# A change to a kernel

A Trainium2 kernel in raw Bass. Each change is traced through the code before it is run; then its result is given, and at the end why.

## The inputs

From the reference program:

~~~python
kernel_name = 'mk_xattn_ffn_d2_seqx_r8_df4a0a'
~~~

The reference program's inputs, by name, type and shape:

~~~text
x: float32 [64, 64, 128]
ctx_768: float32 [64, 64, 96]
mask_BxS_bf1: bool [64, 64]
mask_BxS2_bf1: bool [64, 64]
L0_xattn_Wq: float32 [128, 128]
L0_xattn_Wk: float32 [96, 128]
L0_xattn_Wv: float32 [96, 128]
L0_xattn_W_film_in: float32 [128, 256]
L0_xattn_b_film_in: float32 [256]
L0_xattn_W_film_out: float32 [128, 256]
L0_xattn_b_film_out: float32 [256]
L0_xattn_g_norm_in: float32 [128]
L0_xattn_b_norm_in: float32 [128]
L0_xattn_g_norm_out: float32 [128]
L0_xattn_b_norm_out: float32 [128]
L0_xattn_g_ffn: float32 [128]
L0_xattn_b_ffn: float32 [128]
L0_xattn_W1: float32 [128, 512]
L0_xattn_b1: float32 [512]
L0_xattn_W2: float32 [512, 128]
L0_xattn_b2: float32 [128]
L0_xattn_log_dt: float32 [128]
L0_xattn_A_re: float32 [128, 64]
L0_xattn_A_im: float32 [128, 64]
L0_xattn_C_re: float32 [128, 64]
L0_xattn_C_im: float32 [128, 64]
L0_xattn_D_skip: float32 [128]
L0_xattn_mod_gate: float32 []
L0_ffn_rw1: float32 [128, 512]
L0_ffn_rb1: float32 [512]
L0_ffn_rw2: float32 [512, 8]
L0_ffn_rb2: float32 [8]
L0_ffn_ew1: float32 [8, 128, 512]
L0_ffn_eb1: float32 [8, 512]
L0_ffn_ew2: float32 [8, 512, 128]
L0_ffn_eb2: float32 [8, 128]
L1_xattn_Wq: float32 [128, 128]
L1_xattn_bq: float32 [128]
L1_xattn_Wk: float32 [96, 128]
L1_xattn_bk: float32 [128]
L1_xattn_Wv: float32 [96, 128]
L1_xattn_bv: float32 [128]
L1_xattn_Wo: float32 [128, 128]
L1_xattn_bo: float32 [128]
L1_xattn_scale: float32 [1]
L1_ffn_Wg: float32 [8, 128]
L1_ffn_W1: float32 [8, 256, 128]
L1_ffn_b1: float32 [8, 256]
L1_ffn_A1: float32 [8, 16, 128]
L1_ffn_B1: float32 [8, 256, 16]
L1_ffn_W2: float32 [8, 128, 256]
L1_ffn_b2: float32 [8, 128]
L1_ffn_A2: float32 [8, 16, 256]
L1_ffn_B2: float32 [8, 128, 16]
L1_ffn_W3: float32 [8, 256, 128]
L1_ffn_b3: float32 [8, 256]
L1_ffn_A3: float32 [8, 16, 128]
L1_ffn_B3: float32 [8, 256, 16]
~~~

## The kernel

This version passes the check below. Parts that the changes do not touch are left out, as marked.

~~~python
from contextlib import ExitStack
import numpy as np
import concourse.bass as bass
from concourse import mybir
F32 = mybir.dt.float32
U8 = mybir.dt.uint8
I32 = mybir.dt.int32
U32 = mybir.dt.uint32
F32R = mybir.dt.float32r
ALU = mybir.AluOpType
ACT = mybir.ActivationFunctionType
AX = mybir.AxisListType
P = 128
B, T, D = 64, 64, 128
DC = 96
NT = B * T // P
TB = 4
NBLK = NT // TB
# ... lines 19 to 23 left out
NE = 8
# ... lines 25 to 27 left out
STILE = 256
NTILE = 2 * B * T // STILE + NE - 1
SROWS = (NE - 1) * B * T + NTILE * STILE
SPARE = 2 * B * T
ROW = D + 2
# ... lines 33 to 47 left out
    def did(self, ins):
        ins.then_inc(self.sem, 1)
        self.n += 1
    def wait(self):
        self.eng.wait_ge(self.sem, self.n)
    def then(self, ins):
        self.did(ins)
        self.wait()
# ... lines 56 to 66 left out
    def did(self, ins):
        ins.then_inc(self.sem, 1)
        self.n += 1
        return self.n
    def wait(self, n):
        self.eng.wait_ge(self.sem, n)
class Chip:
    def __init__(self, nc, ctx):
        self.nc, self.ctx = nc, ctx
        self.own, self.before = [], []
    def sb(self, name, shape, dt=F32, ctx=None):
        return (ctx or self.ctx).enter_context(self.nc.sbuf_tensor(name, shape, dt))
    def ps(self, name, shape, ctx, dt=F32):
        return ctx.enter_context(self.nc.psum_tensor(name, shape, dt))
    def sem(self, name):
        self.own.append(self.nc.alloc_semaphore(name=name))
        return self.own[-1]
    def end_phase(self, by=None):
# ... lines 85 to 88 left out
        self.own, self.before = [], self.own
class Tile:
    def __init__(self, t, k, j, fixed):
        self.t, self.k, self.j, self.fixed = t, k, j, fixed
    def by(self, d):
        q = self.j + d
        return Tile(self.t + d, self.k + q // 2, q % 2, self.fixed)
    def real(self):
        return not self.fixed or 0 <= self.t < NT
# ... lines 98 to 105 left out
def march(slot, first, last):
    for t in range(first, last):
        slot(Tile(t, t // 2, t % 2, True))
def after(eng, sem, n):
    if not isinstance(n, int) or n > 0:
        eng.wait_ge(sem, n)
def wide(ap, shape):
    return ap.to_broadcast(shape)
# ... lines 114 to 122 left out
    step.then(pool.tensor_scalar(v, w["mv"][:, :, 1], EPS, None, ALU.add))
    n = v.shape[1]
    pool.tensor_tensor(r, v, w["half"][:, 0:n], ALU.pow).then_inc(done, 1)
def normalise_block(dve, out, src, w):
    for k in range(TB):
        m = dve.tensor_scalar(out[:, k, :], src[:, k, :], w["mv"][:, k, 0:1], w["rstd"][:, k:k + 1], ALU.subtract, ALU.mult)
    return m
class Fold:
    NC = HE // P
    DEPTH = 3
    def __init__(self, C, A, G, ctx):
        self.A, self.G = A, G
        NC = self.NC
# ... lines 136 to 150 left out
    def sync(self, sp):
        A, NC = self.A, self.NC
        def part(dst, src):
            sp.dma_start(dst, src).then_inc(self.s["factors"], 16)
            self.factors += 16
# ... lines 156 to 178 left out
    def turn(self, pe, e):
        after(pe, self.s["bt2_sb"], 1)
        after(pe, self.s["bt_sb"], e)
        pe.transpose(self.pst[:, 2, :], self.br[:, e, :], self.G.ident[:]).then_inc(self.s["bt"], 1)
    def product(self, pe, e):
        b, j, NC, ident = e % self.DEPTH, e % 2, self.NC, self.G.ident
# ... lines 185 to 203 left out
    def keep_turned(self, act, e):
        act.wait_ge(self.s["bt"], e + 1)
        after(act, self.s["w1"], e - 1)
        act.activation(self.bt[e % 2][:], self.pst[:, 2, :], ACT.Copy).then_inc(self.s["bt_sb"], 1)
    def keep_weights(self, act, e):
        G = self.G
# ... lines 210 to 229 left out
        st = C.sb("st", [P, NT, 6], ctx=ctx)
        w = {n: C.sb("w_" + n, [P, NT] + k, ctx=ctx) for n, k in (("mv", [2]), ("v", []), ("a", []), ("rstd", []))}
        shift = C.sb("shift", [P, NT], ctx=ctx)
        w2 = {"mv": C.sb("w_mv2", [P, NT, 2], ctx=ctx), "v": C.sb("w_v2", [P, NT], ctx=ctx), "a": w["a"], "rstd": G.rstd2, "half": G.half}
# ... lines 234 to 287 left out
                step = Steps(pool, s["step"])
# ... lines 289 to 291 left out
                step.then(pool.tensor_tensor(shift[:], w["mv"][:, :, 0], w["rstd"][:], ALU.mult))
                pool.tensor_scalar(shift[:], shift[:], -1.0, None, ALU.mult).then_inc(s["shift"], 1)
                var2 = w2["mv"][:, :, 1]
                step.then(pool.tensor_tensor(var2, w["rstd"][:], w["rstd"][:], ALU.mult))
                step.then(pool.tensor_tensor(var2, var2, w["mv"][:, :, 1], ALU.mult))
# ... lines 297 to 461 left out
        xf, cf = two("xf", [D, P]), two("cf", [DC, P])
# ... lines 463 to 469 left out
        pss = [C.ps(f"pss{j}", [P, 512], ctx) for j in range(2)]
# ... lines 471 to 728 left out
        ln = [{n: C.sb(f"comb_{n}{j}", [P, TB] + k, ctx=ctx) for n, k in (("st", [6]), ("mv", [2]), ("v", []), ("rstd", []))} | {"half": G.half}
              for j in range(2)]
# ... lines 731 to 734 left out
        def tiles(b):
            return slice(b * TB, (b + 1) * TB)
# ... lines 737 to 791 left out
    full = [P, NT, NE]
    e, idx = w["e"], w["idx"]
    for k in range(2):
        oh = w["oh"][k]
# ... lines 796 to 810 left out
         "oh": [C.sb(tag + f"oh{k}", [P, NT, NE], ctx=ctx) for k in range(2)],
         "p": C.sb(tag + "p", [P, 2, NT], ctx=ctx)}
    return w
def first_mlp_and_router(nc, C, A, G):
# ... lines 815 to 817 left out
    with ExitStack() as ctx:
# ... lines 819 to 823 left out
        xs, xf, xf1 = two("mlp_xs", [P, TB, D]), two("mlp_xf", [D, TB * P]), two("rt_xf", [D, TB * P])
        hs, rs = two("mlp_hs", [P, NH, TB * P]), two("rt_rs", [P, NH, TB * P])
        nb = C.sb("mlp_nb", [P, TB, D], ctx=ctx)
        st = [{n: C.sb(f"mlp_ln{q}_{n}", sh, ctx=ctx) for n, sh in (("st", [P, TB, 6]), ("mv", [P, TB, 2]), ("v", [P, TB]),
               ("a", [P, TB]), ("rstd", [P, TB]))} | {"half": G.half} for q in range(3)]
        lg = C.sb("rt_lg", [P, NT, NE], ctx=ctx)
        sel = C.sb("rt_sel", [P, NT, NE], ctx=ctx)
        run = [C.sb(f"rt_run{k}", [P, NT, NE], ctx=ctx) for k in range(2)]
# ... lines 832 to 836 left out
        slot, high, low = (C.sb("rt_" + n, [P, NI], ctx=ctx) for n in ("slot", "high", "low"))
# ... lines 838 to 843 left out
        part = C.sb("rt_part", [P, P], ctx=ctx)
        row = [m[:].rearrange("p c n -> p (c n)").rearrange("p (i r) -> p i r", r=P) for m in (*hs, *rs)]
# ... lines 846 to 849 left out
        psl = psh[0][:].rearrange("p (a n e) -> p a n e", a=2, n=NT)
# ... lines 851 to 855 left out
        var, root = ([C.sem(f"mlp_{n}{q}") for q in range(3)] for n in ("var", "root"))
# ... lines 857 to 859 left out
        with nc.Block() as block:
            @block.sync
            def _(sp):
# ... lines 863 to 868 left out
                slots = G.slots.rearrange("(i p k) w -> p i k w", p=P, k=STILE // P)
                for i in range(SROWS // STILE):
                    sp.dma_start(slots[:, i, :, :], unfilled[:]).then_inc(s["emptied"], 16)
                rows = G.rows.rearrange("(p t) d -> p t d", p=P)
# ... lines 873 to 879 left out
            def _(pool):
# ... lines 881 to 892 left out
                for t in range(-2, NBLK + 1):
# ... lines 894 to 897 left out
                    if blk(t + 2):
                        rows = slice((t + 2) * TB, (t + 3) * TB)
# ... lines 900 to 966 left out
            def _(act):
                act.preload_act_table(ACT.Gelu)
                for t in range(-1, NBLK + 3):
                    if blk(t + 1):
                        act.wait_ge(s["turned"], t + 2)
                        act.activation(xf[(t + 1) % 2][:], pst[:], ACT.Identity, scale=G.vec[:, gv:gv + 1],
                                       bias=G.vec[:, bv:bv + 1]).then_inc(s["xf"], 1)
# ... lines 974 to 1034 left out
                step.then(dve.tensor_tensor(sel[:], w["oh"][0][:], w["oh"][1][:], ALU.add))
# ... lines 1036 to 1043 left out
                dve.sem_inc(s["sel"], 1)
# ... lines 1045 to 1078 left out
def first_experts(nc, C, A, G):
    eb1 = VEC["L0_ffn_eb1"][0]
    S = CAP // P
    with ExitStack() as ctx:
        w1 = [C.sb(f"ew1{j}", [D, HID], ctx=ctx) for j in range(2)]
        w2 = [C.sb(f"ew2{j}", [P, 4, D], ctx=ctx) for j in range(2)]
        AHEAD = 4
# ... lines 1086 to 1097 left out
        rows = [C.sem(f"ex_rows_loaded{j}") for j in range(AHEAD)]
        kept = [C.sem(f"ex_kept{j}") for j in range(2)]
        with nc.Block() as block:
# ... lines 1101 to 1127 left out
            def _(pool):
                def fetch(e):
                    after(pool, s["turned"], e - AHEAD + 1)
                    for k in range(S):
                        pool.indirect_dma_start(xr[e % AHEAD][:, k, :], None, G.rows,
                                                bass.IndirectOffsetOnAxis(ap=G.source[:, S * e + k:S * e + k + 1], axis=0)
                                                ).then_inc(rows[e % AHEAD], 16)
# ... lines 1135 to 1147 left out
            def _(pe):
                def turn(e):
                    pe.wait_ge(rows[e % AHEAD], (e // AHEAD + 1) * S * 16)
                    after(pe, s["turned_sb"], e)
                    for k in range(S):
                        mm = pe.transpose(pst[:, k * P:(k + 1) * P], xr[e % AHEAD][:, k, :], G.ident[:])
                    mm.then_inc(s["turned"], 1)
                turn(0)
                for e in range(NE):
                    j = e % 2
                    pe.wait_ge(loaded[j], (e // 2 + 1) * 32)
                    pe.wait_ge(s["turned_sb"], e + 1)
# ... lines 1160 to 1174 left out
            def _(act):
                act.preload_act_table(ACT.Relu)
                for e in range(NE):
                    after(act, s["y"], e - 1)
                    for c in range(4):
                        act.wait_ge(h_ps[c], e + 1)
                        v = eb1 + 4 * e + c
                        act.activation(hs[e % 2][:, c, :], psh[c][:], ACT.Relu, bias=G.vec[:, v:v + 1]).then_inc(h_sb[c], 1)
            @block.vector
            def _(dve):
                def keep_rows(e):
                    j = e % 2
                    dve.wait_ge(s["y"], e + 1)
                    after(dve, kept[j], e // 2 * S * 16)
                    dve.tensor_copy(ys[j][:], psy[j][:]).then_inc(s["y_sb"], 1)
                dve.memset(G.moe["bd"][:], 0.0).then_inc(s["zero"], 1)
                dve.memset(G.moe["gs"][:], 0.0)
                for e in range(NE):
                    dve.wait_ge(s["turned"], e + 1)
                    dve.tensor_copy(xt[e % 2][:], pst[:]).then_inc(s["turned_sb"], 1)
# ... lines 1195 to 1197 left out
def second_attention_and_router(nc, C, A, G):
    bqi, bki, bvi = (VEC["L1_xattn_" + n][0] for n in ("bq", "bk", "bv"))
    HG = 4
    NP = H1 // 2
    NB = 3
    with ExitStack() as ctx:
        def two(name, shape, dt=F32):
            return [C.sb(f"a1_{name}{j}", shape, dt, ctx=ctx) for j in range(2)]
        wq, wk, wv, wo, bo, sca = (G.att[n] for n in ("wq", "wk", "wv", "wo", "bo", "scale"))
        gs, bd, wg, wgt = (G.moe[n] for n in ("gs", "bd", "wg", "wgt"))
        cst = C.sb("a1_const", [P, D], ctx=ctx)
        cols = C.sb("r2_cols", [P, NE], ctx=ctx)
# ... lines 1210 to 1212 left out
        ones = C.sb("a1_ones", [P, 2, 2, 2, DH1], ctx=ctx)
        vb = two("vb", [P, 2 * NP * 32])
        qt, kr, kb = two("qt", [P, P]), two("kr", [P, P]), two("kb", [P, 2, HG, T])
        mx, dd, pp = two("mx", [P, H1]), two("dd", [P, H1, T]), two("pp", [P, H1, T])
        pt = two("pt", [P, NP, P])
        rt, of = two("rt", [P, P]), two("of", [P, P])
        xf = two("xf", [D, P])
        rb = [C.sb(f"r2_rows{j}", [P, 2, TB, ROW], ctx=ctx) for j in range(NB)]
        full = {n: C.sb("r2_" + n, [P, NT] + k, ctx=ctx) for n, k in (
            ("st", [6]), ("mv", [2]), ("v", []), ("nm", []), ("rstd", []), ("shift", []), ("mc", [NE]), ("lg", [NE]), ("e", [NE]), ("idx", []),
            ("m0", []), ("m1", []), ("d", []), ("q", []), ("sel", [NE]), ("pos", [NE]))}
        gate = C.sb("r2_gate", [P, 2, NT], ctx=ctx)
        oh, prod = C.sb("r2_oh", [P, NBLK, 2, TB, NE], ctx=ctx), C.sb("r2_prod", [P, NBLK, 2, TB, NE], ctx=ctx)
        gx = [C.sb(f"r2_gx{k}", [P, NBLK, TB, NE], ctx=ctx) for k in range(2)]
        slotf, slot = (C.sb("r2_slot" + n, [P, NBLK, 2, TB], dt, ctx=ctx) for n, dt in (("f", F32), ("u", U32)))
        run = C.sb("r2_run", [P, NT + 1, NE], ctx=ctx)
        first = C.sb("r2_first", [P, NE], ctx=ctx)
        home_i = C.sb("r2_home", [P, 2, NT], I32, ctx=ctx)
        tile_i, tile_f = C.sb("r2_tile_i", [P, NTILE], I32, ctx=ctx), C.sb("r2_tile_f", [P, NTILE], ctx=ctx)
        n_t = [C.sb(f"r2_tiles{j}", [P, NE], ctx=ctx) for j in range(2)]
        past, begun = (C.sb("r2_" + n, [P, NTILE, NE - 1], ctx=ctx) for n in ("past", "begun"))
        exp_of, exp_at = (C.sb("r2_" + n, [P, NTILE], ctx=ctx) for n in ("of", "at"))
        gt = C.sb("r2_gt", [P, NBLK, P], ctx=ctx)
        psx = C.ps("a1_psx", [P, 512], ctx)
        pss = [C.ps(f"a1_pss{h}", [P, 2, 512], ctx) for h in range(2)]
        psp = [C.ps(f"a1_psp{h}", [P, 4, P], ctx) for h in range(2)]
# ... lines 1239 to 1245 stand in the diff
        r = {n: C.sem("r2_" + n) for n in (
            "iota", "wg_ps", "wgt", "xf", "logits", "lg", "var", "root", "rows", "d", "exp", "sel", "ranks", "pos", "counted",
            "slot", "gs", "gturned", "gt", "bias", "bias_sum", "dve")}
        sent = [C.sem(f"r2_sent{j}") for j in range(NB)]
        def vb_rows(j, odd):
            whole = vb[j][:]
            return bass.AP(whole.tensor, whole.offset + T * odd * whole.ap[0][0] + DH1 * odd,
                           [[whole.ap[0][0], T], [64, NP], [48, 2], [1, DH1]])
        def tiles(b):
            return slice(b * TB, (b + 1) * TB)
        def part(b):
            return {k: m[:, tiles(b)] for k, m in full.items()} | {"half": G.half}
# ... lines 1258 to 1266 stand in the diff
                step = Steps(pool, s["pool"])
                step.then(pool.memset(m4[:], 1.0))
                for g in range(4):
                    rows = m4[32 * g:32 * g + 32, :]
                    step.then(pool.affine_select(out=rows, in_=rows, compare_op=ALU.is_ge, fill=0.0,
                                                 base=0, pattern=[[-DH1, HG]], channel_multiplier=1))
                    step.then(pool.affine_select(out=rows, in_=rows, compare_op=ALU.is_ge, fill=0.0,
# ... lines 1274 to 1282 left out
                pool.iota(home_i[:], pattern=[[B * T, 2], [1, NT]], base=0, channel_multiplier=NT).then_inc(r["iota"], 1)
                pool.iota(tile_i[:], pattern=[[1, NTILE]], base=0, channel_multiplier=0).then_inc(r["iota"], 1)
                pool.wait_ge(s["ready"], 1)
                def root(b):
                    w = part(b)
                    pool.wait_ge(r["var"], b + 1)
                    step.did(pool.tensor_scalar(w["v"], w["mv"][:, :, 1], EPS, None, ALU.add))
                    step.then(pool.tensor_scalar(w["nm"], w["mv"][:, :, 0], -1.0, None, ALU.mult))
                    step.then(pool.tensor_tensor(w["rstd"], w["v"], w["half"][:, 0:TB], ALU.pow))
                    pool.tensor_tensor(w["shift"], w["nm"], w["rstd"], ALU.mult).then_inc(r["root"], 1)
                def slot_of(x):
# ... lines 1294 to 1301 left out
                                step.then(m)
                        m.then_inc(s["kb"], 1)
                        pool.wait_ge(s["kb"], a.t + 1)
                    if due(x, 3) is not None:
                        root(due(x, 3))
                    b, t = divmod(x.t - PLACE - (TB - 1), TB)
                    if 0 <= b < NBLK:
# ... lines 1309 to 1318 stand in the diff
            def _(pe):
                pe.transpose(psx[:, 384:384 + NE], wg[:], G.ident[0:NE, 0:NE]).then_inc(r["wg_ps"], 1)
                pe.matmul(pso[:, 384:512], wide(G.vec[:, bvi:bvi + 1], [P, P]), wo[:], start=True, stop=True)
                pe.wait_ge(r["wgt"], 1)
                pe.matmul(pso[:, 0:NE], G.ones[:], wgt[:], start=True, stop=True).then_inc(s["const_ps"], 1)
                def slot_of(x):
                    a, g, c, d, n, l = x.by(3), x.by(1), x.by(-1), x.by(-2), x.by(-3), x.by(-4)
                    if g.real():
# ... lines 1327 to 1329 left out
                        for half in range(2):
                            for b in range(2):
                                for h in range(2):
                                    rows = slice(64 * half + 32 * h, 64 * half + 32 * h + 32)
# ... lines 1334 to 1336 left out
                    if a.real() or g.real() or n.real():
# ... lines 1338 to 1351 left out
                        if n.real():
                            pe.wait_ge(s["x"], n.t + 1)
                            mm = pe.transpose(psx[:, 384:512], G.X[:, n.t, :], G.ident[:])
                        mm.then_inc(s["qkv"], 1)
                    ranked = due(x, PLACE)
                    if c.real() or l.real() or ranked is not None:
                        after(pe, s["of"], min(c.t, NT))
                        after(pe, s["x"], min(c.t - 1, NT))
# ... lines 1360 to 1419 stand in the diff
                act.wait_ge(r["wg_ps"], 1)
                act.activation(wgt[:], psx[:, 384:384 + NE], ACT.Copy).then_inc(r["wgt"], 1)
                act.wait_ge(s["ready"], 1)
                act.wait_ge(s["zero"], 2)
                act.wait_ge(r["iota"], 2)
                ident = ACT.Identity
                def exp(g, half):
                    if g.real():
                        act.wait_ge(s["centred"], 2 * g.t + half + 1)
                        after(act, s["turned"], 2 * (g.t - 2) + half + 1)
                        h = slice(8 * half, 8 * half + 8)
                        act.activation(pp[g.j][:, h, :], dd[g.j][:, h, :], ACT.Exp).then_inc(s["exp"], 1)
                def keep_rows(b, k):
                    t = b * TB + k
                    act.activation(rb[b % NB][:, :, k, 0:D], wide(G.X[:, t:t + 1, :], [P, 2, D]), ident,
                                   scale=full["rstd"][:, t:t + 1], bias=full["shift"][:, t:t + 1])
                def slot_of(x):
                    a, g, n = x.by(3), x.by(1), x.by(-3)
                    exp(g, 0)
                    if a.real() or g.real() or n.real():
                        act.wait_ge(s["qkv"], x.t + 4)
                    if a.real():
                        after(act, s["scores"], 2 * (a.t - 1))
                        after(act, s["kb"], a.t - 1)
                        act.activation(kr[a.j][:], psx[:, P:2 * P], ACT.Copy).then_inc(s["k_sb"], 1)
                        act.activation(qt[a.j][:], psx[:, 0:P], ident, scale=sca[:, 0:1], bias=bqs[:, 0:1]).then_inc(s["q_sb"], 1)
                    if n.real():
                        after(act, r["logits"], n.t - 1)
                        act.activation(xf[n.j][:], psx[:, 384:512], ACT.Copy).then_inc(r["xf"], 1)
                    if g.real():
                        after(act, s["o"], g.t - 1)
                        for odd in range(2):
                            v = psx[T * odd:T * odd + T, 256:384].rearrange("p (k c d) -> p k c d", c=2, d=DH1)
# ... lines 1453 to 1461 stand in the diff
                        act.wait_ge(r["root"], b + 1)
# ... lines 1463 to 1483 stand in the diff
                TS, TT = dve.tensor_scalar, dve.tensor_tensor
                shape = [P, TB, NE]
                iota = wide(G.iota8[:].unsqueeze(1), shape)
                dve.wait_ge(s["zero"], 1)
                TS(bqs[:], G.vec[:, bqi:bqi + 1], sca[:, 0:1], None, ALU.mult)
                TS(bk4[:], m4[:], G.vec[:, bki:bki + 1], None, ALU.mult).then_inc(s["ready"], 1)
                dve.memset(run[:, 0, :], 0.0)
                step.did(TS(first[:], G.iota8[:], float(B * T), float(NE * B * T), ALU.mult, ALU.add))
# ... lines 1492 to 1495 left out
                TT(cst[:], bo[:], pso[:, 384:512], ALU.add).then_inc(s["const"], 1)
                def across(ap):
                    return wide(ap.unsqueeze(2), shape)
                def largest(b, k):
                    w = part(b)
                    lg, e, m, idx = w["lg"], w["e"], w[f"m{k}"], w["idx"]
                    step.then(dve.tensor_reduce(m, lg, AX.X, ALU.max))
                    step.then(TT(e, lg, across(m), ALU.is_equal))
                    step.then(TT(e, e, iota, ALU.mult))
                    step.then(dve.tensor_reduce(idx, e, AX.X, ALU.min))
                    step.then(TT(oh[:, b, k, :, :], iota, across(idx), ALU.is_equal))
                def choose_first(b):
                    w = part(b)
                    largest(b, 0)
                    step.then(dve.scalar_tensor_tensor(w["lg"], oh[:, b, 0, :, :], TAKEN, w["lg"], ALU.mult, ALU.add))
# ... lines 1511 to 1525 stand in the diff
                    step.then(TT(prod[:, b], oh[:, b], wide(w["pos"].unsqueeze(1), [P, 2, TB, NE]), ALU.mult))
                    step.then(dve.tensor_reduce(slotf[:, b], prod[:, b], AX.X, ALU.add))
                    dve.tensor_copy(slot[:, b], slotf[:, b])
                    dve.wait_ge(r["exp"], b + 1)
                    step.then(TS(w["q"], w["d"], 1.0, None, ALU.add))
                    step.then(dve.reciprocal(gate[:, 0, tiles(b)], w["q"]))
                    step.then(TT(gate[:, 1, tiles(b)], w["d"], gate[:, 0, tiles(b)], ALU.mult))
                    dve.wait_ge(r["rows"], b + 1)
                    dve.tensor_copy(rb[b % NB][:, :, :, D + 1:D + 2].rearrange("p k t a -> p k (t a)"), gate[:, :, tiles(b)]).then_inc(r["slot"], 1)
                def table():
                    dve.wait_ge(r["counted"], 1)
# ... lines 1537 to 1554 left out
                def slot_of(x):
# ... lines 1556 to 1558 left out
                    def highest(half):
                        m = mx[g.j][:, 8 * half:8 * half + 8].rearrange("p (g h) -> p g h", g=2)
                        dve.wait_ge(s["scores"], 2 * g.t + half + 1)
                        dve.tensor_reduce(m, scores(half), AX.X, ALU.max).then_inc(s["max"], 1)
                    def centre(half):
                        heads = slice(8 * half, 8 * half + 8)
                        m = mx[g.j][:, heads].rearrange("p (g h) -> p g h", g=2)
                        out = dd[g.j][:, heads, :].rearrange("p (g h) k -> p g h k", g=2)
                        dve.wait_ge(s["max"], 2 * g.t + half + 1)
                        after(dve, s["exp"], 2 * (g.t - 2) + half + 1)
                        TT(out, scores(half), wide(m.unsqueeze(3), [P, 2, HG, T]), ALU.subtract).then_inc(s["centred"], 1)
                    if g.real():
                        for half in range(2):
# ... lines 1572 to 1621 stand in the diff
                    TT(rows, rows, pss[b // 2 % 2][:, b % 2, :], ALU.add).then_inc(r["bias_sum"], 1)
def second_experts(nc, C, A, G):
    NC = HE // P
    S = STILE // P
    NX, NW, NY = 12, 8, 6
    WF = 2 * HE + NC * D + 4
    with ExitStack() as ctx:
        def some(n, name, shape, dt=F32):
# ... lines 1630 to 1638 left out
        s = {n: C.sem("e1_" + n) for n in ("y", "y_sb", "turned", "x_high", "x_low", "w_high", "w_low", "away")}
# ... lines 1640 to 1642 left out
        rows, weights, kept = ([C.sem(f"e1_{n}{j}") for j in range(k)] for n, k in (("rows", NX), ("weights", NW), ("kept", NY)))
        def w13(i):
            return wf[i % NW][:, 0:2 * HE].rearrange("d (m c p) -> d m c p", m=2, c=NC)
        with nc.Block() as block:
            @block.sync
            def _(sp):
                for i in range(NTILE):
                    e = sp.value_load(G.tiles[0:1, 0, i:i + 1], min_val=0, max_val=NE - 1)
                    row = sp.value_load(G.tiles[0:1, 1, i:i + 1], min_val=0, max_val=SROWS - STILE)
                    if i >= NX:
                        sp.wait_ge(kept[(i - NX) % NY], ((i - NX) // NY + 1) * S * 16)
                    sp.dma_start(xr[i % NX][:], G.slots[bass.ds(row, STILE), :].rearrange("(p k) w -> p k w", k=S)).then_inc(rows[i % NX], 16)
                    after(sp, s["y"], i - NW + 1)
                    after(sp, hh_sb[NC - 1], i - NW + 1)
                    sp.dma_start(wf[i % NW][:], G.folded[bass.ds(e, 1), :, :].rearrange("a p w -> p (a w)")).then_inc(weights[i % NW], 16)
            @block.tensor
            def _(pe):
                def turn(i):
                    pe.wait_ge(rows[i % NX], (i // NX + 1) * 16)
                    after(pe, s["x_low"], i - 1)
                    for k in range(S):
                        mm = pe.transpose(pst[i % 2][:, k * P:(k + 1) * P], xr[i % NX][:, k, 0:D], G.ident[:])
                    mm.then_inc(s["turned"], 1)
# ... lines 1666 to 1691 left out
            def _(act):
                act.preload_act_table(ACT.Silu)
                def high(i):
                    act.wait_ge(weights[i % NW], (i // NW + 1) * 16)
                    after(act, h_ps[1][NC - 1], i - 1)
                    act.activation(wh[i % 2][:], w13(i), ACT.Copy).then_inc(s["w_high"], 1)
                    act.wait_ge(s["turned"], i + 1)
                    act.activation(XH[i % 2][:], pst[i % 2][:], ACT.Copy).then_inc(s["x_high"], 1)
                high(0)
                for i in range(NTILE):
                    if i + 1 < NTILE:
                        high(i + 1)
                    for c in range(NC):
# ... lines 1705 to 1707 left out
                        act.activation(sg[i % 2][:, c, :], psh[0][c][:], ACT.Silu, bias=wf[i % NW][:, k:k + 1]).then_inc(silu[c], 1)
# ... lines 1709 to 1718 left out
            def _(dve):
                def low(i):
                    dve.wait_ge(s["w_high"], i + 1)
                    after(dve, h_ps[1][NC - 1], i - 1)
                    dve.tensor_tensor(wl[i % 2][:], w13(i), wh[i % 2][:].bitcast(F32), ALU.subtract).then_inc(s["w_low"], 1)
                    dve.wait_ge(s["x_high"], i + 1)
                    dve.tensor_tensor(XL[i % 2][:], pst[i % 2][:], XH[i % 2][:].bitcast(F32), ALU.subtract).then_inc(s["x_low"], 1)
# ... lines 1726 to 1749 left out
def combine_pairs(nc, C, G):
    with ExitStack() as ctx:
# ... lines 1752 to 1755 left out
        def tiles(b):
            return slice(b * TB, (b + 1) * TB)
# ... lines 1758 to 1775 left out
                    dve.tensor_tensor(x, x, ya[:, 1, tiles(b), :], ALU.add).then_inc(s["both"], 1)
class Globals:
    pass
def program(nc, A, out, last=99):
    with ExitStack() as ctx:
        C, G = Chip(nc, ctx), Globals()
        G.kd = nc.dram_tensor("s4d_kernel", (D, P), F32, kind="Internal").ap()
        G.rows = nc.dram_tensor("rows", (B * T, D), F32, kind="Internal").ap()
        G.planes = nc.dram_tensor("planes", (1 + 2 * B * T + NE * CAP, D), F32, kind="Internal").ap()
        G.slots = nc.dram_tensor("expert_slots", (SROWS, ROW), F32, kind="Internal").ap()
        G.folded = nc.dram_tensor("folded_weights", (NE, P, 2 * HE + HE // P * D + 4), F32, kind="Internal").ap()
        G.pair = nc.dram_tensor("expert_pairs", (SPARE + NTILE * STILE, D), F32, kind="Internal").ap()
        G.out = out
        G.X = C.sb("X", [P, NT, D])
        G.XT = C.sb("XT", [P, NT, D])
        G.ctxT = C.sb("ctxT", [DC, B * T])
        G.ident = C.sb("ident", [P, P])
        G.triu = C.sb("triu", [P, P])
        G.ones = C.sb("ones", [P, P])
        G.onesrow = C.sb("onesrow", [1, P])
        G.iota8 = C.sb("iota8", [P, NE])
        G.vec = C.sb("vec", [P, NVEC])
        G.tmask = C.sb("tmask", [P, NT])
        G.mg = C.sb("mg", [P, 1])
        G.dt = C.sb("dt", [P, 1])
        G.rstd2 = C.sb("rstd2", [P, NT])
        G.half = C.sb("minus_half", [P, NT])
        G.w13 = C.sb("w13_folded", [D, NE, 2, HE // P, P])
        G.w2 = C.sb("w2_folded", [P, NE, HE // P, D])
        G.mlp = {n: C.sb("mlp_" + n, k) for n, k in (("w1", [D, HID]), ("rw1", [D, HID]), ("w2", [P, HID // P, D]),
                 ("rw2", [P, HID // P, 32]), ("b2", [P, D]), ("gout", [P, D]), ("bout", [P, D]), ("rb2", [P, NE]))}
# ... lines 1807 to 1864 left out
~~~

## The check

Each version is built for the chip and then run in the instruction-level simulator with its race detector on. The run must end, and the outputs must be finite and agree with the reference within bounds. A version can fail by a data race, a semaphore race, a deadlock, NaN or inf, wrong values, a read of memory that it has not written, or a refusal by the build. The simulator fills memory that was never written with NaN and refuses most reads of bytes that still belong to an earlier tile.

## Change 1, to the kernel above

~~~diff
--- before.py
+++ after.py
@@ -1239,7 +1239,7 @@
         pso = C.ps("a1_pso", [P, 512], ctx)
         psl = pso[:, 384:384 + TB * NE]
         psr = pso[:, 384 + TB * NE:384 + 2 * TB * NE]
-        psn = pso[:, 384 + 2 * TB * NE:384 + 2 * TB * NE + NE]
+        psn = psp[0][:, 0, TB * NE:TB * NE + NE]
         s = {n: C.sem("a1_" + n) for n in (
             "ready", "const_ps", "const", "zero", "qkv", "v_sb", "q_sb", "k_sb", "kb",
             "scores", "max", "centred", "exp", "turned", "turned_sb", "inverse", "o", "of", "y", "x", "pool")}
@@ -1258,9 +1258,16 @@
         def due(x, lag):
             b, rest = divmod(x.t - lag - (TB - 1), TB)
             return b if rest == 0 and 0 <= b < NBLK else None
+        def outcome(t):
+            return pss[1][:, 0, :] if t == NT - 1 else pso
+        def result(t):
+            return {NT - 3: pss[0][:, 0, P:2 * P], NT - 2: pss[0][:, 1, P:2 * P], NT - 1: pss[0][:, 0, P:2 * P]}.get(t, pso[:, P:2 * P])
+        def rank_place(b):
+            return {LAST - 1: pss[1][:, 1, 0:TB * NE], LAST: psp[0][:, 0, 0:TB * NE]}.get(b, psr)
         def done(x, lag):
             return max(0, min(NBLK, (x.t - 1 - lag - (TB - 1)) // TB + 1))
-        LG, SEL, PLACE = 4, 5, 6
+        LG, PLACE = 4, 5
+        LAST = NBLK - 1
         with nc.Block() as block:
             @block.gpsimd
             def _(pool):
@@ -1309,10 +1316,20 @@
                         if t == 0:
                             pool.wait_ge(r["rows"], b + 1)
                             pool.wait_ge(r["slot"], b + 1)
-                        for k in range(2):
-                            pool.indirect_dma_start(G.slots, bass.IndirectOffsetOnAxis(ap=slot[:, b, k, t:t + 1], axis=0),
-                                                    rb[b % NB][:, k, t, :], None).then_inc(sent[b % NB], 16)
-                march(slot_of, -3, NT + PLACE + TB - 1)
+                        send(b, t)
+                def send(b, t):
+                    for k in range(2):
+                        pool.indirect_dma_start(G.slots, bass.IndirectOffsetOnAxis(ap=slot[:, b, k, t:t + 1], axis=0),
+                                                rb[b % NB][:, k, t, :], None).then_inc(sent[b % NB], 16)
+                march(slot_of, -3, NT - 1)
+                send(LAST - 2, TB - 1)
+                for b in (LAST - 1, LAST):
+                    pool.wait_ge(r["rows"], b + 1)
+                    pool.wait_ge(r["slot"], b + 1)
+                    for t in range(TB):
+                        if b < LAST and t == 2:
+                            root(LAST)
+                        send(b, t)
                 for j in range(NB):
                     pool.wait_ge(sent[j], 2 * TB * 16 * len(range(j, NBLK, NB)))
             @block.tensor
@@ -1360,60 +1377,103 @@
                         after(pe, r["lg"], done(x, LG))
                         after(pe, r["pos"], done(x, PLACE))
                     if c.real():
-                        pe.wait_ge(s["turned_sb"], 2 * c.t + 2)
-                        pe.wait_ge(s["v_sb"], c.t + 1)
-                        if c.t == 0:
-                            pe.wait_ge(s["const"], 1)
-                        for b in range(2):
-                            for odd in range(2):
-                                for i in range(4):
-                                    k = 2 * i + odd
-                                    mm = pe.matmul(pso[32 * i:32 * i + 32, T * b:T * b + T],
-                                                   vb[c.j][:, 32 * (NP * b + k):32 * (NP * b + k) + 32],
-                                                   pt[c.j][:, k, T * b:T * b + T], start=odd == 0, stop=odd == 1)
-                        for b in range(2):
-                            for odd in range(2):
-                                for i in range(4):
-                                    mm = pe.matmul(pso[32 * i:32 * i + 32, 256 + T * b:256 + T * b + T],
-                                                   ones[:, odd].rearrange("p s o d -> p (s o d)"),
-                                                   pt[c.j][:, 2 * i + odd, T * b:T * b + T], start=odd == 0, stop=odd == 1)
-                        mm.then_inc(s["o"], 1)
+                        attend(c)
                     if l.real():
-                        pe.wait_ge(r["xf"], l.t + 1)
-                        k = l.t % TB
-                        pe.matmul(psl[:, k * NE:(k + 1) * NE], xf[l.j][:], wgt[:], start=True, stop=True).then_inc(r["logits"], 1)
+                        logits(l)
                     if ranked is not None:
-                        pe.wait_ge(r["sel"], ranked + 1)
-                        if ranked == NBLK - 1:
-                            pe.matmul(psn, G.ones[:], run[:, NT, :], start=True, stop=True).then_inc(r["counted"], 1)
-                        pe.matmul(psr, G.triu[:], full["sel"][:, tiles(ranked)].rearrange("p k e -> p (k e)"), start=True, stop=False)
-                        pe.matmul(psr, G.ones[:], run[:, tiles(ranked), :].rearrange("p k e -> p (k e)"),
-                                  start=False, stop=True).then_inc(r["ranks"], 1)
+                        ranks(ranked)
                     if d.real():
-                        pe.wait_ge(s["of"], d.t + 1)
                         after(pe, s["x"], d.t)
-                        pe.matmul(pso[:, P:2 * P], G.onesrow[:], cst[0:1, :], start=True, stop=False)
-                        pe.matmul(pso[:, P:2 * P], of[d.j][:], wo[:], start=False, stop=True).then_inc(s["y"], 1)
+                        project(d)
                     if x.real():
-                        for half in range(2):
-                            pe.wait_ge(s["exp"], 2 * x.t + half + 1)
-                            after(pe, s["turned_sb"], 2 * x.t + half - 1)
-                            for k in range(4):
-                                h = 8 * half + 2 * k
-                                mm = pe.transpose(psp[half][:, k, :], pp[x.j][:, h:h + 2, :].rearrange("p h k -> p (h k)"), G.ident[:])
-                            mm.then_inc(s["turned"], 1)
-                march(slot_of, -3, NT + PLACE)
-                pe.wait_ge(r["gs"], 1)
+                        turn(x)
+                def attend(c):
+                    pe.wait_ge(s["turned_sb"], 2 * c.t + 2)
+                    pe.wait_ge(s["v_sb"], c.t + 1)
+                    if c.t == 0:
+                        pe.wait_ge(s["const"], 1)
+                    out = outcome(c.t)
+                    for b in range(2):
+                        for odd in range(2):
+                            for i in range(4):
+                                k = 2 * i + odd
+                                mm = pe.matmul(out[32 * i:32 * i + 32, T * b:T * b + T],
+                                               vb[c.j][:, 32 * (NP * b + k):32 * (NP * b + k) + 32],
+                                               pt[c.j][:, k, T * b:T * b + T], start=odd == 0, stop=odd == 1)
+                    for b in range(2):
+                        for odd in range(2):
+                            for i in range(4):
+                                mm = pe.matmul(out[32 * i:32 * i + 32, 256 + T * b:256 + T * b + T],
+                                               ones[:, odd].rearrange("p s o d -> p (s o d)"),
+                                               pt[c.j][:, 2 * i + odd, T * b:T * b + T], start=odd == 0, stop=odd == 1)
+                    mm.then_inc(s["o"], 1)
+                def logits(l):
+                    pe.wait_ge(r["xf"], l.t + 1)
+                    k = l.t % TB
+                    pe.matmul(psl[:, k * NE:(k + 1) * NE], xf[l.j][:], wgt[:], start=True, stop=True).then_inc(r["logits"], 1)
+                def ranks(b):
+                    pe.wait_ge(r["sel"], b + 1)
+                    out = rank_place(b)
+                    pe.matmul(out, G.triu[:], full["sel"][:, tiles(b)].rearrange("p k e -> p (k e)"), start=True, stop=False)
+                    pe.matmul(out, G.ones[:], run[:, tiles(b), :].rearrange("p k e -> p (k e)"),
+                              start=False, stop=True).then_inc(r["ranks"], 1)
+                def project(d):
+                    pe.wait_ge(s["of"], d.t + 1)
+                    out = result(d.t)
+                    pe.matmul(out, G.onesrow[:], cst[0:1, :], start=True, stop=False)
+                    pe.matmul(out, of[d.j][:], wo[:], start=False, stop=True).then_inc(s["y"], 1)
+                def turn(x):
+                    for half in range(2):
+                        pe.wait_ge(s["exp"], 2 * x.t + half + 1)
+                        after(pe, s["turned_sb"], 2 * x.t + half - 1)
+                        for k in range(4):
+                            h = 8 * half + 2 * k
+                            mm = pe.transpose(psp[half][:, k, :], pp[x.j][:, h:h + 2, :].rearrange("p h k -> p (h k)"), G.ident[:])
+                        mm.then_inc(s["turned"], 1)
+                def turn_row(n):
+                    pe.wait_ge(s["x"], n.t + 1)
+                    after(pe, r["xf"], n.t)
+                    pe.transpose(psx[:, 384:512], G.X[:, n.t, :], G.ident[:]).then_inc(s["qkv"], 1)
+                march(slot_of, -3, NT - 1)
+                t0, t1, t2, t3 = (Tile(t, t // 2, t % 2, True) for t in range(NT - 4, NT))
+                turn(t3)
+                pe.wait_ge(s["x"], t0.t + 1)
+                logits(t0.by(-1))
+                pe.wait_ge(s["v_sb"], NT)
+                turn_row(t0)
+                pe.wait_ge(s["centred"], 2 * NT)
+                project(t1)
+                pe.wait_ge(r["lg"], LAST)
+                attend(t2)
+                attend(t3)
+                ranks(LAST - 1)
+                turn_row(t1)
+                project(t2)
+                pe.wait_ge(s["of"], t2.t + 1)
+                logits(t0)
+                logits(t1)
+                turn_row(t2)
+                pe.wait_ge(s["x"], t1.t + 1)
+                project(t3)
+                logits(t2)
+                turn_row(t3)
+                logits(t3)
+                pe.wait_ge(s["turned_sb"], 2 * NT)
+                ranks(LAST)
+                pe.matmul(psn, G.ones[:], run[:, NT, :], start=True, stop=True).then_inc(r["counted"], 1)
                 for half in range(2):
+                    pe.wait_ge(r["gs"], half + 1)
+                    after(pe, r["gt"], half)
                     for k in range(4):
-                        mm = pe.transpose(psp[half][:, k, :], gs[:, 4 * half + k, :, :].rearrange("p k e -> p (k e)"), G.ident[:])
+                        mm = pe.transpose(psp[1][:, k, :], gs[:, 4 * half + k, :, :].rearrange("p k e -> p (k e)"), G.ident[:])
                     mm.then_inc(r["gturned"], 1)
-                for b in range(NBLK):
-                    if b % 4 == 0:
-                        pe.wait_ge(r["gt"], b // 4 + 1)
-                    after(pe, r["bias_sum"], b - 3)
-                    pe.matmul(pss[b // 2 % 2][:, b % 2, :], gt[:, b, :], bd[:].rearrange("p k d -> p (k d)"),
-                              start=True, stop=True).then_inc(r["bias"], 1)
+                    pe.wait_ge(r["gt"], half + 1)
+                    for b in range(4 * half, 4 * half + 4):
+                        pe.wait_ge(s["x"], NT)
+                        pe.wait_ge(r["pos"], LAST)
+                        after(pe, r["bias_sum"], b - 3)
+                        pe.matmul(pss[b // 2 % 2][:, b % 2, :], gt[:, b, :], bd[:].rearrange("p k d -> p (k d)"),
+                                  start=True, stop=True).then_inc(r["bias"], 1)
             @block.scalar
             def _(act):
                 act.preload_act_table(ACT.Exp)
@@ -1453,9 +1513,7 @@
                             m = act.activation(vb_rows(g.j, odd), v, ACT.Copy)
                         m.then_inc(s["v_sb"], 1)
                     if due(x, PLACE) is not None:
-                        b = due(x, PLACE)
-                        act.wait_ge(r["d"], b + 1)
-                        act.activation(part(b)["d"], part(b)["d"], ACT.Exp).then_inc(r["exp"], 1)
+                        second_gate(due(x, PLACE))
                     exp(g, 1)
                     if due(x, LG) is not None:
                         b = due(x, LG)
@@ -1463,21 +1521,48 @@
                         after(act, sent[b % NB], 2 * TB * 16 * (b // NB))
                         keep_rows(b, 0)
                         keep_rows(b, 1)
-                    if due(x, SEL) is not None:
-                        b = due(x, SEL)
+                    if x.real():
+                        keep_turned(x)
+                    if due(x, LG) is not None:
+                        b = due(x, LG)
                         keep_rows(b, 2)
                         keep_rows(b, 3)
-                        h = rb[b % NB][:, :, :, D:D + 1].bitcast(U32).rearrange("p k t a -> p k (t a)")
-                        act.activation(h, home_i[:, :, tiles(b)], ACT.Copy).then_inc(r["rows"], 1)
-                    if x.real():
-                        after(act, s["o"], x.t - 1)
-                        for half in range(2):
-                            act.wait_ge(s["turned"], 2 * x.t + half + 1)
-                            act.activation(pt[x.j][:, 4 * half:4 * half + 4, :], psp[half][:], ACT.Copy).then_inc(s["turned_sb"], 1)
-                march(slot_of, -3, NT + PLACE)
+                        keep_places(b)
+                def keep_places(b):
+                    h = rb[b % NB][:, :, :, D:D + 1].bitcast(U32).rearrange("p k t a -> p k (t a)")
+                    act.activation(h, home_i[:, :, tiles(b)], ACT.Copy).then_inc(r["rows"], 1)
+                def keep_turned(x):
+                    after(act, s["o"], x.t - 1)
+                    for half in range(2):
+                        act.wait_ge(s["turned"], 2 * x.t + half + 1)
+                        act.activation(pt[x.j][:, 4 * half:4 * half + 4, :], psp[half][:], ACT.Copy).then_inc(s["turned_sb"], 1)
+                def keep_row(n):
+                    act.wait_ge(s["qkv"], n.t + 7)
+                    after(act, r["logits"], n.t - 1)
+                    act.activation(xf[n.j][:], psx[:, 384:512], ACT.Copy).then_inc(r["xf"], 1)
+                def second_gate(b):
+                    act.wait_ge(r["d"], b + 1)
+                    act.activation(part(b)["d"], part(b)["d"], ACT.Exp).then_inc(r["exp"], 1)
+                march(slot_of, -3, NT - 1)
+                t0, t1, t2, t3 = (Tile(t, t // 2, t % 2, True) for t in range(NT - 4, NT))
+                keep_turned(t3)
+                keep_row(t0)
+                for b in (LAST - 1, LAST):
+                    act.wait_ge(r["root"], b + 1)
+                    after(act, sent[b % NB], 2 * TB * 16 * (b // NB))
+                    keep_rows(b, 0)
+                    keep_rows(b, 1)
+                    second_gate(b)
+                    keep_rows(b, 2)
+                    keep_rows(b, 3)
+                    keep_places(b)
+                    if b < LAST:
+                        keep_row(t1)
+                        keep_row(t2)
+                        keep_row(t3)
                 for half in range(2):
                     act.wait_ge(r["gturned"], half + 1)
-                    act.activation(gt[:, 4 * half:4 * half + 4, :], psp[half][:], ACT.Copy).then_inc(r["gt"], 1)
+                    act.activation(gt[:, 4 * half:4 * half + 4, :], psp[1][:], ACT.Copy).then_inc(r["gt"], 1)
             @block.vector
             def _(dve):
                 step = Steps(dve, r["dve"])
@@ -1511,15 +1596,19 @@
                 def choose_second(b):
                     w = part(b)
                     largest(b, 1)
-                    step.then(TT(w["d"], w["m1"], w["m0"], ALU.subtract))
-                    dve.wait_ge(r["root"], b + 1)
-                    TT(w["d"], w["d"], w["rstd"], ALU.mult).then_inc(r["d"], 1)
                     step.then(TT(w["sel"], oh[:, b, 0, :, :], oh[:, b, 1, :, :], ALU.add))
                     for t in range(b * TB, (b + 1) * TB):
                         m = TT(run[:, t + 1, :], run[:, t, :], full["sel"][:, t, :], ALU.add)
                         if t + 1 < (b + 1) * TB:
                             step.then(m)
                     m.then_inc(r["sel"], 1)
+                    step.then(TT(w["d"], w["m1"], w["m0"], ALU.subtract))
+                    dve.wait_ge(r["root"], b + 1)
+                    TT(w["d"], w["d"], w["rstd"], ALU.mult).then_inc(r["d"], 1)
+                def place_ranks(b):
+                    ranks = rank_place(b).rearrange("p (k e) -> p k e", e=NE)
+                    dve.wait_ge(r["ranks"], b + 1)
+                    TT(part(b)["pos"], ranks, wide(first[:].unsqueeze(1), shape), ALU.add).then_inc(r["pos"], 1)
                 def place(b):
                     w = part(b)
                     dve.wait_ge(r["pos"], b + 1)
@@ -1572,50 +1661,87 @@
                             highest(half)
                             centre(half)
                     if n.real():
-                        dve.wait_ge(s["x"], n.t + 1)
-                        step.did(dve.bn_stats(full["st"][:, n.t, :], G.X[:, n.t, :]))
+                        statistics(n)
                     if c.real():
-                        dve.wait_ge(s["o"], c.t + 1)
-                        after(dve, s["y"], c.t)
-                        dve.reciprocal(rt[c.j][:], pso[:, 2 * P:3 * P]).then_inc(s["inverse"], 1)
-                        dve.wait_ge(s["inverse"], c.t + 1)
-                        TT(of[c.j][:], pso[:, 0:P], rt[c.j][:], ALU.mult).then_inc(s["of"], 1)
+                        normalise(c)
                     if n.real():
                         step.wait()
                         m = dve.bn_aggr(full["mv"][:, n.t, :], full["st"][:, n.t, :])
                         if due(x, 3) is not None:
                             m.then_inc(r["var"], 1)
-                            dve.wait_ge(r["var"], due(x, 3) + 1)
-                            w = part(due(x, 3))
-                            step.did(TT(w["mc"], across(w["mv"][:, :, 0]), wide(cols[:].unsqueeze(1), shape), ALU.mult))
+                            means(due(x, 3))
                     after(dve, s["y"], min(c.t, NT))
                     if due(x, LG) is not None:
-                        b = due(x, LG)
-                        w = part(b)
-                        step.wait()
-                        dve.wait_ge(r["logits"], (b + 1) * TB)
-                        TT(w["lg"], psl.rearrange("p (k e) -> p k e", e=NE), w["mc"], ALU.subtract).then_inc(r["lg"], 1)
+                        centre_logits(due(x, LG))
                     if due(x, PLACE) is not None:
-                        b = due(x, PLACE)
-                        dve.wait_ge(r["ranks"], b + 1)
-                        TT(part(b)["pos"], psr.rearrange("p (k e) -> p k e", e=NE), wide(first[:].unsqueeze(1), shape), ALU.add).then_inc(r["pos"], 1)
+                        place_ranks(due(x, PLACE))
                     if d.real():
-                        row = G.X[:, d.t, :]
-                        dve.wait_ge(s["y"], d.t + 1)
-                        TT(row, row, pso[:, P:2 * P], ALU.add).then_inc(s["x"], 1)
+                        add_result(d)
                     if due(x, LG) is not None:
                         dve.wait_ge(r["lg"], due(x, LG) + 1)
                         choose_first(due(x, LG))
-                    if due(x, SEL) is not None:
-                        choose_second(due(x, SEL))
+                        choose_second(due(x, LG))
                     if due(x, PLACE) is not None:
                         place(due(x, PLACE))
-                march(slot_of, -1, NT + PLACE)
+                def statistics(n):
+                    dve.wait_ge(s["x"], n.t + 1)
+                    step.did(dve.bn_stats(full["st"][:, n.t, :], G.X[:, n.t, :]))
+                def normalise(c):
+                    out = outcome(c.t)
+                    dve.wait_ge(s["o"], c.t + 1)
+                    after(dve, s["y"], min(c.t, NT - 2))
+                    dve.reciprocal(rt[c.j][:], out[:, 2 * P:3 * P]).then_inc(s["inverse"], 1)
+                    dve.wait_ge(s["inverse"], c.t + 1)
+                    TT(of[c.j][:], out[:, 0:P], rt[c.j][:], ALU.mult).then_inc(s["of"], 1)
+                def means(b):
+                    dve.wait_ge(r["var"], b + 1)
+                    w = part(b)
+                    step.did(TT(w["mc"], across(w["mv"][:, :, 0]), wide(cols[:].unsqueeze(1), shape), ALU.mult))
+                def centre_logits(b):
+                    w = part(b)
+                    step.wait()
+                    dve.wait_ge(r["logits"], (b + 1) * TB)
+                    TT(w["lg"], psl.rearrange("p (k e) -> p k e", e=NE), w["mc"], ALU.subtract).then_inc(r["lg"], 1)
+                def add_result(d):
+                    row = G.X[:, d.t, :]
+                    dve.wait_ge(s["y"], d.t + 1)
+                    TT(row, row, result(d.t), ALU.add).then_inc(s["x"], 1)
+                def gates(half):
+                    q, tq = slice(4 * half, 4 * half + 4), slice(4 * half * TB, 4 * (half + 1) * TB)
+                    p0, p1 = (wide(gate[:, k, tq].rearrange("p (b t) -> p b t", t=TB).unsqueeze(3), [P, 4, TB, NE]) for k in range(2))
+                    step.did(TT(gx[0][:, q], oh[:, q, 0], p0, ALU.mult))
+                    step.then(TT(gx[1][:, q], oh[:, q, 1], p1, ALU.mult))
+                    TT(gs[:, q, :, 0:NE], gx[0][:, q], gx[1][:, q], ALU.add).then_inc(r["gs"], 1)
+                march(slot_of, -1, NT - 1)
+                t0, t1, t2, t3 = (Tile(t, t // 2, t % 2, True) for t in range(NT - 4, NT))
+                centre_logits(LAST - 1)
+                dve.wait_ge(r["lg"], LAST)
+                choose_first(LAST - 1)
+                choose_second(LAST - 1)
+                add_result(t1)
+                normalise(t2)
+                place_ranks(LAST - 1)
+                place(LAST - 1)
+                normalise(t3)
+                add_result(t2)
+                for n in (t0, t1, t2):
+                    statistics(n)
+                add_result(t3)
+                statistics(t3)
+                step.wait()
+                for n in (t0, t1, t2, t3):
+                    m = dve.bn_aggr(full["mv"][:, n.t, :], full["st"][:, n.t, :])
+                m.then_inc(r["var"], 1)
+                means(LAST)
+                centre_logits(LAST)
+                dve.wait_ge(r["lg"], LAST + 1)
+                choose_first(LAST)
+                choose_second(LAST)
+                place_ranks(LAST)
+                place(LAST)
+                gates(0)
+                gates(1)
                 table()
-                p0, p1 = (wide(gate[:, k, :].rearrange("p (b t) -> p b t", t=TB).unsqueeze(3), [P, NBLK, TB, NE]) for k in range(2))
-                step.did(TT(gx[0][:], oh[:, :, 0], p0, ALU.mult))
-                step.then(TT(gx[1][:], oh[:, :, 1], p1, ALU.mult))
-                TT(gs[:, :, :, 0:NE], gx[0][:], gx[1][:], ALU.add).then_inc(r["gs"], 1)
                 for b in range(NBLK):
                     dve.wait_ge(r["bias"], b + 1)
                     rows = G.X[:, tiles(b), :].rearrange("p k d -> p (k d)")
~~~

### Trace

**Step 1, the hunks.**
- PSUM names: `psn` leaves `pso` for `psp[0][:, 0, 32:40]`.
- Helpers: `outcome`, `result` and `rank_place` pick PSUM places for the last tiles. LG=4, PLACE=5, SEL is removed, LAST=7 (NT=32, NBLK=8, TB=4).
- gpsimd: `send`, a march that ends at x=30, then tail sends and `root(LAST)`.
- tensor: the bodies become functions and the tail is hand-ordered over `psx`, `pss`, `psp`, `pso`. Gate transposes use `psp[1]` only, and bias matmuls follow in halves.
- scalar: `keep_turned`, `keep_row`, `second_gate`, `keep_places`, with a hand-written tail.
- vector: `choose_second` raises `sel` before `d`, the tail is hand-ordered, and `gates` works in halves before `table()`.

**Step 2, march bounds.** `due(x, 3)` gives x=4b+6, so b=6 falls at x=30. `due(x, LG)` gives x=4b+7, so b=5 is last at x=27. `due(x, PLACE)` gives x=4b+8, so b=5 is last at x=28. Pool sends at x=28, 29, 30 cover b=5, t=0..2, and `send(LAST - 2, TB - 1)` covers t=3. Blocks 6 and 7 follow, so each of the 64 sends occurs once, and the final `sent` totals hold.

**Step 3, qkv and xf.** Slots -3..30 raise `qkv` 34 times. `turn_row(t0)` makes 35, and `keep_row` asks 28+7=35; t3 asks 38, the fourth. Could a transpose overwrite `psx[:, 384:512]` before it is copied? `after(pe, r["xf"], n.t)` demands 28, 29, 30, 31 copies. Could Act still read V from that bank? `pe.wait_ge(s["v_sb"], NT)` covers the last V copy, for g=31 at x=30. For `xf`, `keep_row(t3)` waits for 30 logits, the 30th being tile 29, which used the same buffer.

**Step 4, entry to the tensor tail.** `turn(t3)` needs `exp` 64 (g=31 at x=30) and `turned_sb` 61 and 62, all from the march. `pe.wait_ge(s["x"], 29)` is met by `add_result(28)` at x=30, so Vector has left `pso` before `logits` of tile 27 writes it. `project(t1)` writes `pss[0]` bank 0 after `centred` 64, when the score reads have ended. `attend(t2)` writes `pso` after `lg` 7 (the `psl` read), while `of` 30, waited for in `project(t1)`, covers the read by `normalise(29)`.

**Step 5, middle of the tail.** `attend(t3)` writes `pss[1][:, 0]` and waits for `turned_sb` 64, raised by `keep_turned(t3)`. That asks `o` 30, which the march supplies. `ranks(6)` writes `pss[1][:, 1]`, another bank. `normalise(t2)` reads `pso` at `o` 31; the tensor queue next writes `pso` in `logits(t0)`, which stands behind `pe.wait_ge(s["of"], 31)`. `project(t2)` uses `pss[0]` bank 1. `project(t3)` returns to `pss[0]` bank 0 only after `x` 30, the add of tile 29. These banks are separated by waits.

**Step 6, is there a cycle?** Vector: `choose_second(6)` needs `root` 7 (pool, x=30). `place(6)` needs `ranks` 7, `exp` 7 and `rows` 7. Act reaches `second_gate(6)` after `keep_row(t0)`, which needs the transpose of t0, and PE issues that without any tail product of Vector. Act's `sent[0]` threshold of 256 is blocks 0 and 3; `sent[1]` for block 7 is blocks 1 and 4. Pool sends block 6 tiles 0 and 1, then `root(7)` waits for `var` 8, which needs `y` 32 and no later send. Act's `root` 8 follows. No ring appears.

**Step 7, Vector's tail statistics.** Four `bn_stats` count through `step.did`, then `step.wait()` holds the `bn_aggr` loop. Only the last `bn_aggr` raises `var`. The Trainium skill's PSUM page calls the Vector queue strict FIFO, so that completion stands after the three before it, and `means(7)` waits for `var` 8. In `choose_second`, `m1` was already waited for by `step.then`, and moving `sel` ahead changes none of its inputs.

**Step 8, last ranks and the count.** After `logits(t3)`:
`pe.wait_ge(s["turned_sb"], 2 * NT)`
`ranks(LAST)`
`pe.matmul(psn, G.ones[:], run[:, NT, :], start=True, stop=True).then_inc(r["counted"], 1)`
`ranks(7)` writes `psp[0][:, 0, 0:32]` and its second matmul raises `ranks` to 8. `psn` is `psp[0][:, 0, 32:40]`. `psp[0]` is [P, 4, 128] fp32, 2048 bytes per partition, which is one bank. Both places lie in it on all four quadrants.

Who reads there? `place_ranks(LAST)` does `dve.wait_ge(r["ranks"], b + 1)` and then `TT(part(b)["pos"], ranks, ...)` on `psp[0][:, 0, 0:32]`. As soon as `ranks` is 8 this read may begin. Does anything hold the count matmul until `pos` is 8? Between the two tensor instructions there is no wait. Does Vector wait for `counted` before the read? That wait is the first line of `table()`, after `place` and both `gates`. Neither direction is ordered.

**Step 9, does sharing only a bank matter?** The columns are disjoint, so bytes do not collide. The Trainium skill's PSUM page says a TensorE write and a VectorE read in one bank and quadrant at once raise a collision even at disjoint columns, and that guarding must be per bank. The removed code issued the count before the rank matmuls, so `ranks` implied that both were done. In the march, `after(dve, s["y"], min(c.t, NT))` precedes reads of `psl` and `psr`, holding them until `project` has left `pso`. The tail has no counterpart for `psp[0]`.

**Step 10, remaining places.** Gate transposes use `psp[1]`; half 1 waits for `gt` 1, so the copied bytes are safe. Bias matmuls wait for `x` 32, `pos` 7 and `bias_sum` b-3; `pos` 7 covers the `pss[1]` bank 1 read of block 6, and `of` 32 in `project(t3)` covers its bank 0 read. `table()` reads `psn` after `counted`. The start flag of the count clears only written-bits, after the rank accumulation has finished, so values stay right. The middle of `table` is left out and is not needed here.

**Step 11, weighing.** One fault stands: the count matmul into `psp[0]` and Vector's read of the last ranks from the same bank have no ordering edge on any schedule. Numbers would probably be right in a value-only run, and nothing hangs. The forecast is a data race reported as a PSUM bank conflict on `psp[0]`. The remaining doubt is whether the detector looks at banks and order, or only at overlapping bytes or time.

Verdict before the run: it fails with a data race (chance of passing: 13 in 100).

### Result

The version failed with a data race.

~~~text
PsumBankConflict: PSUM bank conflict (core 0): DVE READ(a1_psp0) and the earlier PE WRITE(a1_psp0) both use PSUM bank 5, partitions 0-31, and nothing orders them: the earlier instruction is PE instruction #3149 and engine DVE is only synchronized with PE instructions through #3148.
Prior Instruction I-11686 :  PE Matmult out=[dt.float32@a1_psp0_set+32:[[512, 128], [1, 8]]] in=[dt.float32@r2_run_set+256:[[264, 128], [1, 8]], dt.float32@ones_set:[[128, 128], [1, 128]]] start_tensor_calc=True stop_tensor_calc=True tile_size=(128, 128) tile_position=(0, 0)  update:S[r2_counted]++1
Current Instruction I-13627 : DVE TensorTensor wait:S[r2_ranks]>=8 out=[dt.float32@r2_pos_set+224:[[256, 128], [1, 32]]] in=[dt.float32@a1_psp0_set:[[512, 128], [1, 32]], dt.float32@r2_first_set:[[8, 128], [0, 4], [1, 8]]] op=AluOpType.add  update:S[r2_pos]++1
~~~

## Trying a fix

Step 8 found this: PE #3149 is the `psn` matmul into a1_psp0 columns 32 to 39, while `place_ranks(LAST)` waits only for `r2_ranks` >= 8, which covers #3148. Issuing the count ahead of the ranks, behind `sel` 8, makes that wait cover both without holding PE for `pos`.

~~~diff
--- before.py
+++ after.py
@@ -1460,6 +1460,7 @@
                 logits(t3)
                 pe.wait_ge(s["turned_sb"], 2 * NT)
+                pe.wait_ge(r["sel"], NBLK)
+                pe.matmul(psn, G.ones[:], run[:, NT, :], start=True, stop=True).then_inc(r["counted"], 1)
                 ranks(LAST)
-                pe.matmul(psn, G.ones[:], run[:, NT, :], start=True, stop=True).then_inc(r["counted"], 1)
                 for half in range(2):
                     pe.wait_ge(r["gs"], half + 1)
~~~

The count now precedes both rank matmuls, so `ranks` 8 orders every tensor write to `psp[0]` before Vector's read. `sel` 8 guards `run[:, NT, :]` and is raised by `choose_second(LAST)` before Vector waits for ranks, so no cycle forms. The rank start flag clears bits in the bank but leaves the count's data, as in the original order. The other printed tail accesses have bank guards; a race hidden behind this one or in left-out lines remains the risk. Chance of passing: 88 in 100.

The patched version passed the check.

The run confirms that, with the count matmul issued first, `ranks` 8 covers all three tensor writes that the last read has to follow; the patched version was not run on a chip. The patch cures the fault and keeps `psn` in `psp[0]`. It gives up issuing the last ranks ahead of the count. Another place to mend is the count itself, behind a wait for `pos` 8, which would hold the tensor queue; no run tested that.

## Why change 1 failed

The rule is that two engines' accesses to one PSUM bank and quadrant need an order, even at disjoint columns. The simulator's race detector enforces it, and the Trainium skill's PSUM page states it. In the starting kernel the count matmul also shared a bank with the ranks, but it stood before the rank matmuls, so `ranks` covered it.

A chip is exposed too: by that page, an overlapping TensorE write and VectorE read raise `PSUM_COLLISION` and can return wrong data. How often they would overlap here is not run.

The trace in hindsight. Steps 8 and 9 decided it, and both hold. The result settles the doubt in step 11, whether the detector judges by bank and order: it does, since the reported column ranges are disjoint and the message names the missing order ("nothing orders them"). The pass of the patched version supports the closed suspicions of steps 3 to 7 and 10 as far as the simulator goes. The middle of `table` was left out, and the finding did not rest on it.

To carry over. When a small PSUM result is moved into another bank or its matmul is placed after an increment, check per bank and quadrant that every other engine's access there is ordered with that matmul, for example because it waits, directly or through a chain of other waits, for that matmul's own increment or that of a later matmul or transpose of the same queue, or because the matmul waits in such a way for the access; disjoint columns do not help.
